# A change to a kernel

A Trainium2 kernel in Tile for eight cores. Each change is traced through the code before it is run; then its result is given, and at the end why.

## The inputs

From the reference program:

~~~python
kernel_name = 'mk_vit_tower_d2_tok_img1024_r4_e45bf7'
~~~

The reference program's inputs, by name, type and shape, before any split over the cores:

~~~text
x: bfloat16 [32, 3, 96, 96]
L0_tok_W_lin: bfloat16 [256, 768]
L0_tok_b_lin: bfloat16 [256]
L0_tok_class_token: bfloat16 [1, 1, 256]
L0_tok_position_embeddings: bfloat16 [1, 37, 256]
L0_attn_wq: bfloat16 [16, 64, 256]
L0_attn_wk: bfloat16 [16, 64, 256]
L0_attn_wv: bfloat16 [16, 64, 256]
L0_attn_wo: bfloat16 [256, 1024]
L0_ffn_w1: bfloat16 [256, 1024]
L0_ffn_b1: bfloat16 [1024]
L0_ffn_w2: bfloat16 [1024, 256]
L0_ffn_b2: bfloat16 [256]
L1_attn_Wq: bfloat16 [256, 1024]
L1_attn_Wk: bfloat16 [256, 1024]
L1_attn_Wv: bfloat16 [256, 1024]
L1_attn_Wo: bfloat16 [1024, 256]
L1_attn_bo: bfloat16 [256]
L1_ffn_gate_weight: bfloat16 [8, 256]
L1_ffn_w1: bfloat16 [8, 1024, 256]
L1_ffn_b1: bfloat16 [8, 1024]
L1_ffn_w2: bfloat16 [8, 256, 1024]
L1_ffn_b2: bfloat16 [8, 256]
~~~

## The kernel

This version passes the check below. Parts that the changes do not touch are left out, as marked.

~~~python
import numpy as np
import ml_dtypes
import concourse.bass as bass
from concourse import mybir
BF = mybir.dt.bfloat16
F16 = mybir.dt.float16
F32 = mybir.dt.float32
ALU = mybir.AluOpType
ACTF = mybir.ActivationFunctionType
AX = mybir.AxisListType
RG = [list(range(8))]
CORES = ("core_a", "core_b", "hbm")
NT = 148
S = 37
NEG = -8.0e9
KSEL = 9472 - 6144 + 1
NIT = 5
MAGIC = 49152.0
MAGIC4 = 3145728.0
GRPF = ((0, 2), (2, 3), (5, 3))
BACT = (0,)
FILL = (6, 8, 2, 2, 2, 6, 8, 6, 3, 2, 3)
GRP3 = ((0, 3), (3, 3), (6, 2))
def input_shard_spec():
    return {
        "x": (CORES, None, None, None),
        "L0_attn_wq": (CORES, None, None),
        "L0_attn_wk": (CORES, None, None),
        "L0_attn_wv": (CORES, None, None),
        "L0_attn_wo": (None, CORES),
        "L1_ffn_w1": (CORES, None, None),
        "L1_ffn_w2": (CORES, None, None),
    }
def _bf(a):
    return np.ascontiguousarray(a).astype(ml_dtypes.bfloat16)
def _consts():
    ident = np.eye(128, dtype=np.float32)
# ... lines 38 to 41 left out
    masks = np.zeros((128, 37), np.float32)
    par2 = np.zeros((128, 2), np.float32)
    for b in (0, 64):
        for q in range(37):
            masks[b + q, q + 1:] = NEG
            par2[b + q, b // 64] = 1.0
    tsel = np.zeros((8, 8, NT), np.float32)
    for j in range(8):
        tsel[j, j, :] = 1.0
    f32c = np.zeros((128, 16 + NIT), np.float32)
    for p in range(128):
        f32c[p, p // 8] = 1.0
    for i in range(NIT):
        f32c[:, 16 + i] = (np.arange(128) // 8 + 1) * 2.0 / 17.0 ** (i + 1)
    return dict(
        c0=_bf(np.concatenate([ident, np.pad(selpos, ((0, 89), (0, 0))), masks, par2], axis=1)),
        tsel=_bf(tsel.reshape(8, -1)), f32c=f32c)
def kernel(tc, ins, outs):
    nc = tc.nc
    ET = mybir.EngineType
    with tc.manual_schedule(engines={ET.PE, ET.DVE, ET.Activation}):
        _body(tc, nc, ins, outs)
def _body(tc, nc, ins, outs):
    out = outs[0]
    K = _consts()
    dr = {n: nc.inline_tensor(a, name="kc_" + n) for n, a in K.items()}
    with tc.sbuf_pool(name="sb", bufs=1) as sb:
        def T(shape, dt, name):
            return sb.tile(shape, dt, name=name)
        cmA = tc.sbuf_pool(name="sbA", bufs=1)
        sbA = cmA.__enter__()
        def TA(shape, dt, name):
            return sbA.tile(shape, dt, name=name)
        warm = T([1, 4], F32, "warm")
# ... lines 76 to 82 left out
        V_ = nc.vector
        A_ = nc.scalar
# ... lines 85 to 87 left out
        A_.dma_start(out=c0[:], in_=dr["c0"][:, :])
        nc.sync.dma_start(out=xr[:], in_=ins["x"].rearrange("b c (hp p) w -> (b c hp) (p w)", p=16))
        A_.dma_start(out=wsn[:, 1, :], in_=ins["L0_attn_wk"].rearrange("h e d -> (h e) d"))
# ... lines 91 to 97 left out
        ident = c0[:, 0:128]
        selpos = c0[:, 128:202]
        masks = c0[:, 202:239]
        par2 = c0[:, 239:241]
        e1n = TA([128, 8, 256], BF, "e1n")
        e2n = T([128, 2, 1024], BF, "e2n")
        fw1 = T([128, 2, 1024], BF, "fw1")
        fw2 = T([128, 8, 256], BF, "fw2")
        XT = TA([128, 6, NT], BF, "XT")
# ... lines 107 to 111 left out
        onesh = T([128, 128], F16, "onesh")
        nc.gpsimd.memset(onesh[:], 1.0)
        bm4 = T([128, 3], F32, "bm4")
# ... lines 115 to 120 left out
        QT = T([128, 8, 176], BF, "QT")
        KT = T([128, 8, 176], BF, "KT")
# ... lines 123 to 125 left out
        PT = [T([128, 8, 2, 64], BF, f"PT{i}") for i in range(2)]
# ... lines 127 to 129 left out
        tsel = T([128, 8, NT], BF, "tsel")
        nc.gpsimd.memset(tsel[:], 0.0)
        fb1 = T([128, 128], BF, "fb1")
        nc.gpsimd.memset(fb1[:], 0.0)
        eb1 = T([128, 8, 128], BF, "eb1")
        nc.gpsimd.memset(eb1[:], 0.0)
        rows = T([1, 2, 256], BF, "rows")
        gw = T([8, 256], BF, "gw")
        eb2 = T([8, 256], BF, "eb2")
        fcst = T([128, 16 + NIT], F32, "fcst")
        grp = fcst[:, 0:16]
        w1l = [T([128, 2, 1024], BF, "L1" + n) for n in ("Wq", "Wk", "Wv")]
        wo1 = T([128, 8, 256], BF, "L1Wo")
        def later_loads():
            L = nc.sync.dma_start
            for t in (e1n[0:1, 0, 0:1], e2n[0:1, 0, 0:1], fw1[0:1, 0, 0:1], fw2[0:1, 0, 0:1]):
                V_.memset(t, 0.0)
            L(out=e1n[:], in_=ins["L1_ffn_w1"][0].rearrange("(t p) d -> p t d", p=128))
            L(out=fw1[:], in_=ins["L0_ffn_w1"].rearrange("(t p) d -> p t d", p=128))
            L(out=e2n[:], in_=ins["L1_ffn_w2"][0].rearrange("(t p) d -> p t d", p=128))
            L(out=tsel[0:8].rearrange("p a b -> p (a b)"), in_=dr["tsel"][:, :])
            L(out=fb1[0:8, :], in_=ins["L0_ffn_b1"].rearrange("(t p) -> t p", p=128))
            L(out=rows[:, 0, :], in_=ins["L0_ffn_b2"][:].unsqueeze(0))
            L(out=fw2[:], in_=ins["L0_ffn_w2"].rearrange("(t p) d -> p t d", p=128))
            L(out=gw[:], in_=ins["L1_ffn_gate_weight"][:, :])
            for n, t in zip(("Wq", "Wk", "Wv"), w1l):
                L(out=t[:], in_=ins["L1_attn_" + n].rearrange("(t p) d -> p t d", p=128))
            L(out=wo1[:], in_=ins["L1_attn_Wo"].rearrange("(t p) d -> p t d", p=128))
            L(out=rows[:, 1, :], in_=ins["L1_attn_bo"][:].unsqueeze(0))
            L(out=eb1[0:8, :, :], in_=ins["L1_ffn_b1"].rearrange("e (t p) -> t e p", p=128))
            L(out=fcst[:], in_=dr["f32c"][:, :])
            L(out=eb2[:], in_=ins["L1_ffn_b2"][:, :])
        wlT = T([128, 6, 256], BF, "wlT")
        wsT = T([128, 1024], BF, "wsT")
# ... lines 164 to 168 left out
        E2 = T([128, 8, 2048], BF, "E2")
# ... lines 170 to 175 left out
        V = [T([128, 16, 65], BF, f"V{t}") for t in range(2)]
# ... lines 177 to 183 left out
        OT = [[T([128, 4, 74], BF, f"OT{t}{i}") for i in range(2)] for t in range(2)]
        Lraw = T([8, NT], F32, "Lraw")
        Ln = T([128, NT], F32, "Ln")
        Lall = T([128, 8, NT], F32, "Lall")
# ... lines 188 to 196 left out
        invB = T([128, 1], F32, "invB")
        def cp(eng, o, i):
            if eng is A_:
                A_.copy(o, i)
            else:
                eng.tensor_copy(o, i)
        with tc.psum_pool(name="pd", bufs=1) as pd:
          scr = pd.tile([128, 512], F32, name="scr")
          def fill(n, w=512):
              for _ in range(n):
                  nc.tensor.matmul(scr[:, 0:w], lhsT=wide[:, 0:128], rhs=wide[:, 0:w], start=True, stop=True, skip_group_check=True)
          with tc.psum_pool(name="pp", bufs=7) as pp:
            def PS(name="ps"):
                return pp.tile([128, 512], F32, tag="ps", name=name)
            def PSB(name="psb"):
                return pp.tile([128, 1024], BF, tag="ps", name=name)
# ... lines 213 to 253 left out
            for t in range(2):
                o = h0[t][0:74, 0:256]
                for ft in range(6):
                    nc.tensor.matmul(o, lhsT=XT[:, ft, 74 * t:74 * t + 74], rhs=wlT[:, ft, :], start=False, stop=(ft == 5))
            def ln_stats(t, src):
                V_.bn_stats(st[t][:], src)
                V_.bn_aggr(mv[t][:], st[t][:])
                V_.tensor_scalar(ve[t][:], mv[t][:, 1:2], 1e-5, None, op0=ALU.add)
                nc.gpsimd.tensor_tensor(rstd[t][:], ve[t][:], mhalf[0:74, :], op=ALU.pow)
            def ln_finish(srcs, pad=False):
                p = PSB()
                for t in range(2):
                    V_.tensor_scalar(xn[t][:], srcs[t], mv[t][:, 0:1], rstd[t][:], op0=ALU.subtract, op1=ALU.mult)
                    for k in range(2):
                        nc.tensor.transpose(p[:, k * NT + t * 74:k * NT + t * 74 + 74], xn[t][:, k * 128:(k + 1) * 128], ident[0:74, 0:74])
                V_.tensor_copy(xnT[:, :, :], p[:, 0:2 * NT].rearrange("p (k n) -> p k n", k=2))
                if pad:
                    A_.copy(xnP[:, :, :, 0:37], p[:, 0:2 * NT].rearrange("p (k i s) -> p k i s", k=2, i=4))
            def attention(l, wq, wk, wv, wo, bo, mid):
                for g, (t0, n) in enumerate(GRP3):
                    for wt, dst, eng in ((wq, QT, A_), (wk, KT, V_)):
                        p = PS()
                        for j in range(n):
                            for k in range(2):
                                nc.tensor.matmul(p[:, j * NT:(j + 1) * NT], lhsT=wt(k, t0 + j), rhs=xnT[:, k, :], start=(k == 0), stop=(k == 1))
                        cp(eng, dst[:, t0:t0 + n, 0:NT], p[:, 0:n * NT].rearrange("p (a b) -> p a b", a=n))
                def vproj(pair, n, eng):
                    p = PS("pv")
                    for k in range(2):
                        nc.tensor.matmul(p[:, :], lhsT=xnP[:, k, 2 * pair:2 * pair + 2, :].rearrange("p a b -> p (a b)"), rhs=wv(k, n), start=(k == 0), stop=(k == 1))
                    cp(eng, V[pair][:, n * 8:n * 8 + 8, 0:64], p[:, :].rearrange("p (h e) -> p h e", h=8))
                def scores(pair):
                    ps = []
                    for ip in range(2):
                        img = pair * 2 + ip
                        p = PS("psc")
                        pv3 = p[:, 0:296].rearrange("p (a b) -> p a b", a=8)
                        if l == 0:
                            nc.tensor.matmul(pv3, lhsT=ident, rhs=masks.unsqueeze(1).to_broadcast([128, 8, 37]), start=True, stop=False, skip_group_check=True)
                        for par in range(2):
                            b = par * 64
                            for hp in range(8):
                                nc.tensor.matmul(p[b:b + 64, hp * 37:hp * 37 + 37], lhsT=QT[b:b + 64, hp, img * 37:img * 37 + 64],
                                                 rhs=KT[b:b + 64, hp, img * 37:img * 37 + 37], start=(l == 1 and hp == 0), stop=False, skip_group_check=True)
                        V_.tensor_reduce(negm[:, img, :], pv3, axis=AX.X, op=ALU.max, negate=True)
                        ps.append(pv3)
                    return ps
                def soft(pair, ps):
                    for ip in range(2):
                        nc.tensor.matmul(ps[ip], lhsT=ident, rhs=negm[:, pair * 2 + ip, :].unsqueeze(2).to_broadcast([128, 8, 37]), start=False, stop=True, skip_group_check=True)
                        A_.activation(Pm[pair][:, :, ip, 0:37], ps[ip], ACTF.Exp, scale=0.125)
                def ptr(pair, eng):
                    p = PSB("ppt")
                    for hp in range(8):
                        nc.tensor.transpose(p[:, hp * 128:hp * 128 + 128], Pm[pair][:, hp, :, :].rearrange("p a b -> p (a b)"), ident)
                    cp(eng, PT[pair][:, :, :, 0:37], p[:, :].rearrange("p (h i q) -> p h i q", h=8, i=2)[:, :, :, 0:37])
                def pv(pair):
                    work = []
                    for h0_, n in ((0, 4), (4, 6), (10, 6)):
                        pso = PS("pso")
                        pv3 = pso[:, 0:n * 65].rearrange("p (h e) -> p h e", h=n)
                        for ip in range(2):
                            b = ip * 64
                            for j in range(n):
                                hd = h0_ + j
                                nc.tensor.matmul(pso[b:b + 64, j * 65:j * 65 + 65], lhsT=PT[pair][b:b + 37, hd // 2, hd % 2, :], rhs=V[pair][b:b + 37, hd, :],
                                                 start=True, stop=True, skip_group_check=True)
                        if h0_ == 0:
                            A_.copy(Og[pair][:], pv3)
                            pv3 = Og[pair][:]
                        work.append((h0_, n, pv3))
                    o3 = On[pair][:].rearrange("p a b c -> p (a b) c")
                    def rec(i):
                        h0_, n, pv3 = work[i]
                        V_.reciprocal(rsum[i][:, pair, 0:n], pv3[:, :, 64])
                    def mul(i, eng):
                        h0_, n, pv3 = work[i]
                        eng.tensor_tensor((Op[pair][:] if i == 0 else o3[:, h0_:h0_ + n, :]), pv3[:, :, 0:64], rsum[i][:, pair, 0:n].unsqueeze(2).to_broadcast([128, n, 64]), op=ALU.mult)
                    rec(1)
                    rec(0)
                    mul(0, nc.gpsimd)
                    mul(1, V_)
                    rec(2)
                    mul(2, V_)
                def otr(pair):
                    for i, eng in ((1, V_), (0, A_)):
                        pT = PSB("pT")
                        for j in range(4):
                            hp = i * 4 + j
                            src = Op[pair][:, 2 * hp:2 * hp + 2, :].rearrange("p a b -> p (a b)") if hp < 2 else On[pair][:, hp, :, :].rearrange("p a b -> p (a b)")
                            nc.tensor.transpose(pT[:, j * 128:j * 128 + 128], src, ident)
                        cp(eng, OT[pair][i][:].rearrange("p h (i s) -> p h i s", i=2), pT[:, 0:512].rearrange("p (h i s) -> p h i s", h=4, i=2)[:, :, :, 0:37])
                def proj(t):
                    p = PS("po")
                    o = p[0:74, 0:256]
                    if bo is not None:
                        nc.tensor.matmul(o, lhsT=ones[0:1, 0:74], rhs=bo, start=True, stop=False)
                    for j, hp in enumerate((4, 5, 6, 7, 0, 1, 2, 3)):
                        nc.tensor.matmul(o, lhsT=OT[t][hp // 4][:, hp % 4, :], rhs=wo(hp), start=(j == 0 and bo is None), stop=(j == 7))
                    V_.tensor_tensor(h[t][:], h[t][:], o, op=ALU.add)
                    ln_stats(t, h[t][:])
                vproj(0, 0, A_)
                fill(FILL[8])
                p0 = scores(0)
                p1 = scores(1)
                vproj(0, 1, A_)
                vproj(1, 0, V_)
                soft(0, p0)
                vproj(1, 1, V_)
                soft(1, p1)
                fill(FILL[2])
                ptr(0, V_)
                fill(FILL[3])
                pv(0)
                ptr(1, A_)
                m0 = mid(0)
                pv(1)
                m1 = mid(1)
                otr(0)
                proj(0)
                otr(1)
                fill(FILL[4])
                proj(1)
                for m in (m0, m1):
                    if m:
                        m()
                A_.activation(warm[:, 2:3], OT[1][0][0:1, 0, 0:1], ACTF.Gelu if l == 0 else ACTF.Gelu_apprx_tanh)
            for t in range(2):
                ln_stats(t, h0[t][0:74, 0:256])
            fill(FILL[1])
            ln_finish([h0[0][0:74, 0:256], h0[1][0:74, 0:256]], True)
            for t in range(2):
                A_.copy(h[t][:], h0[t][0:74, 0:256])
            def tre1(k):
                p = PSB()
                for t in range(8):
                    nc.tensor.transpose(p[:, t * 128:t * 128 + 128], e1n[:, t, k * 128:(k + 1) * 128], ident)
                return lambda: A_.copy(e1T[:, k, :], p[:, :])
            def tre2(i):
                p = PSB()
                for j in range(4):
                    for dt in range(2):
                        nc.tensor.transpose(p[:, j * 256 + dt * 128:j * 256 + dt * 128 + 128], e2n[:, dt, (i * 4 + j) * 128:(i * 4 + j + 1) * 128], ident)
                A_.copy(e2T[:, i * 4:i * 4 + 4, :].rearrange("p a b -> p (a b)"), p[:, :])
# ... lines 398 to 405 left out
            cmA.__exit__(None, None, None)
            cmF = tc.sbuf_pool(name="sbF", bufs=1, reuse_waits="tile")
            sbF = cmF.__enter__()
            yb = sbF.tile([128, 8, NT], BF, name="yb")
            GR = []
            for g, (t0, n) in enumerate(GRPF):
# ... lines 412 to 417 left out
                W = n * NT
                GR.append((t0, n, p, W) + tuple(sbF.tile([128, W], F32, name=f"{nm}{g}") for nm in ("xq", "w", "u", "g0", "g1")))
# ... lines 420 to 422 left out
            def f1(g):
                t0, n, p, W, xq, w, u, g0, g1 = GR[g]
                if g == 1:
                    A_.activation(xq[:], p[:, 0:W], ACTF.Identity, bias=bm4[:, 2:3])
                else:
                    V_.tensor_scalar(xq[:], p[:, 0:W], MAGIC, None, op0=ALU.add)
                V_.tensor_scalar(w[:], xq[:], MAGIC + 0.125, MAGIC4, op0=ALU.subtract, op1=ALU.add)
            def f2(g):
                t0, n, p, W, xq, w, u, g0, g1 = GR[g]
                A_.activation(g0[:], w[:], ACTF.Gelu, bias=bm4[:, 0:1])
                A_.activation(g1[:], w[:], ACTF.Gelu, bias=bm4[:, 1:2])
            def fu(g):
                t0, n, p, W, xq, w, u, g0, g1 = GR[g]
                if g < 2:
                    V_.scalar_tensor_tensor(u[:], w[:], MAGIC4 - MAGIC, xq[:], op0=ALU.subtract, op1=ALU.subtract)
                else:
                    nc.gpsimd.tensor_scalar(u[:], w[:], MAGIC4 - MAGIC, None, op0=ALU.subtract)
                    nc.gpsimd.tensor_tensor(u[:], u[:], xq[:], op=ALU.subtract)
            def f3(g):
                t0, n, p, W, xq, w, u, g0, g1 = GR[g]
                yv = yb[:, t0:t0 + n, :].rearrange("p a b -> p (a b)")
                return [lambda: (V_ if g < 2 else nc.gpsimd).tensor_tensor(xq[:], g1[:], g0[:], op=ALU.subtract),
                        lambda: V_.scalar_tensor_tensor(w[:], u[:], -4.0, xq[:], op0=ALU.mult, op1=ALU.mult),
                        lambda: V_.tensor_tensor(xq[:], w[:], g0[:], op=ALU.add),
                        lambda: V_.tensor_scalar(yv, xq[:], MAGIC, MAGIC, op0=ALU.add, op1=ALU.subtract)]
            def mmf2(g):
                t0, n = GR[g][:2]
                for t in range(2):
                    for j in range(t0, t0 + n):
                        nc.tensor.matmul(pf[t][0:74, 0:256], lhsT=yb[:, j, t * 74:t * 74 + 74], rhs=fw2[:, j, :], start=False, stop=(j == 7))
            f1(0)
            fu(0)
            f1(1)
            f2(0)
            f1(2)
            f2(1)
            fu(2)
            a, b, c = f3(0), f3(1), f3(2)
            a[0]()
            fu(1)
            f2(2)
            c[0]()
            tre2(0)
            tre2(1)
            with tc.collective(replica_groups=RG, shared_outs=[E2[:]], sems=1, stream="w") as cc:
                (r1,) = cc.sems
                cc.remote_dma_broadcast_einops(E2[:], e2T[:].rearrange("p a b -> p (a b)"), remote_sem=r1, repeat="R p f -> S p R f")
                cc.wait_inc(r1, 16, acquire=[E2[:]])
            fill(FILL[6])
            for f in (a[1], b[0], a[2], b[1], a[3]):
                f()
            mmf2(0)
            fill(FILL[9])
            for f in (b[2], c[1], b[3]):
                f()
            mmf2(1)
            fill(FILL[10])
            A_.activation(warm[:, 3:4], GR[2][8][0:1, 0:1], ACTF.Exp)
            c[2]()
            c[3]()
            mmf2(2)
            fo = [sbF.tile([74, 256], F32, name=f"fo{t}") for t in range(2)]
            for t in range(2):
                A_.activation(fo[t][:], pf[t][0:74, 0:256], ACTF.Identity, bias=bm4[0:74, 2:3])
                V_.scalar_tensor_tensor(h[t][:], fo[t][:], MAGIC, h[t][:], op0=ALU.subtract, op1=ALU.add)
                ln_stats(t, h[t][:])
            cmF.__exit__(None, None, None)
            p = PSB()
            for k in range(2):
                nc.tensor.transpose(p[:, k * 8:k * 8 + 8], gw[:, k * 128:(k + 1) * 128], ident[0:8, 0:8])
            A_.copy(gws[:], p[:, 0:16].rearrange("p (k e) -> p k e", k=2))
            A_.activation(gsq[:], gw[:], ACTF.Square, accum_out=gss[:])
            A_.activation(gsh[:], gss[:], ACTF.Copy, scale=1.01)
            p = PS()
            nc.tensor.matmul(p[0:1, 0:8], lhsT=gsh[:], rhs=ident[0:8, 0:8], start=True, stop=True)
            V_.tensor_reduce(gmx[:], p[0:1, 0:8], axis=AX.X, op=ALU.max)
            nc.tensor.matmul(p[:, 16:17], lhsT=ones[0:1, :], rhs=gmx[:], start=True, stop=True, skip_group_check=True)
            A_.activation(bnd[:], p[:, 16:17], ACTF.Copy, scale=272.0, bias=1e-30)
            p = PSB()
            for t in range(8):
                nc.tensor.transpose(p[:, t * 8:t * 8 + 8], eb1n[:, t * 128:(t + 1) * 128], ident[0:8, 0:8])
            A_.copy(eb1T[:], p[:, 0:64])
            fill(FILL[7])
            ln_finish([h[0][:], h[1][:]], True)
            for k in range(2):
                nc.gpsimd.tensor_copy(gwT[:, k, :, :], gws[:, k, :].unsqueeze(1).to_broadcast([128, 16, 8]))
            nc.gpsimd.tensor_tensor(invB[:], bnd[:], mhalf[:, 0:1], op=ALU.pow)
            attention(1, lambda k, t: w1l[0][:, k, t * 128:(t + 1) * 128], lambda k, t: w1l[1][:, k, t * 128:(t + 1) * 128],
                      lambda k, n: w1l[2][:, k, n * 512:(n + 1) * 512], lambda hp: wo1[:, hp, :], rows[0:1, 1, :], lambda i: None)
            fill(FILL[7])
            ln_finish([h[0][:], h[1][:]])
            p = PS()
            for k in range(2):
                nc.tensor.matmul(p[:, 0:NT], lhsT=gwT[:, k, :, :].rearrange("p a b -> p (a b)"), rhs=xnT[:, k, :], start=(k == 0), stop=(k == 1))
            V_.tensor_scalar(Ln[:], p[:, 0:NT], invB[:], None, op0=ALU.mult)
            A_.copy(Lraw[:], p[0:8, 0:NT])
        with tc.collective(replica_groups=RG, shared_outs=[Lall[:]], sems=1, stream="l") as cc:
            (r1,) = cc.sems
            cc.remote_dma_broadcast_einops(Lall[:], Ln[:], remote_sem=r1, repeat="R p f -> S p R f")
            cc.wait_inc(r1, 16, acquire=[Lall[:]])
        cmB = tc.sbuf_pool(name="sbB", bufs=1, reuse_waits="tile")
        sbB = cmB.__enter__()
        def TB(shape, dt, name):
            return sbB.tile(shape, dt, name=name)
        hT = [TB([128, 8, NT], BF, f"hT{e}") for e in range(8)]
        junk = TB([128, 8 * NT], BF, "junk")
        j16 = TB([128, 16], F32, "j16")
        cnt = TB([128, 1], F32, "cnt")
        sc = TB([128, 16], F16, "sc")
        nst = TB([128, 1], F32, "nst")
        lo = TB([128, 1], F32, "lo")
        tb = TB([128, 1], F32, "tb")
        thr = TB([128, 1], F32, "thr")
        gT = TB([8, NT], BF, "gT")
        Gbc = TB([128, 8, NT], BF, "Gbc")
        z = [TB([128, 2, NT], BF, f"z{e}") for e in range(4)]
        zg = [TB([128, NT], BF, f"zg{e}") for e in range(2)]
        res = TB([74, 2, 256], BF, "res")
        fin = [TB([74, 8, 256], BF, f"fin{t}") for t in range(2)]
        with tc.psum_pool(name="pm", bufs=1, reuse_waits="tile") as pm, tc.psum_pool(name="pg", bufs=2, reuse_waits="tile") as pg, tc.psum_pool(name="pm2", bufs=5, reuse_waits="tile") as pm2:
            fo2 = pm.tile([128, 512], F32, name="fo2")
            pc = pg.tile([128, 512], F32, tag="g", name="pc")
            def mm1(e, grp3):
                t0, n = grp3
                p = pm2.tile([128, 512], F32, tag="h", name="ph")
                pv = p[:, 0:n * NT].rearrange("p (a b) -> p a b", a=n)
                pe = t0 not in BACT
                if pe:
                    nc.tensor.matmul(pv, lhsT=eb1[:, e, :], rhs=tsel[:, t0:t0 + n, :], start=True, stop=False, skip_group_check=True)
                for j in range(n):
                    for k in range(2):
                        nc.tensor.matmul(p[:, j * NT:(j + 1) * NT], lhsT=E1[:, e, k * 1024 + (t0 + j) * 128:k * 1024 + (t0 + j + 1) * 128], rhs=xnT[:, k, :], start=(not pe and k == 0), stop=(k == 1), skip_group_check=True)
                if pe:
                    A_.activation(hT[e][:, t0:t0 + n, :], pv, ACTF.Gelu_apprx_tanh)
                else:
                    for j in range(n):
                        A_.activation(hT[e][:, t0 + j, :], p[:, j * NT:(j + 1) * NT], ACTF.Gelu_apprx_tanh, bias=eb1T[:, (t0 + j) * 8 + e:(t0 + j) * 8 + e + 1])
            ys = {}
            def mm2(e):
                y = pm2.tile([128, 512], F32, tag="h", name="y")
                ys[e] = y
                for dt in range(2):
                    for t in range(8):
                        nc.tensor.matmul(y[:, dt * NT:(dt + 1) * NT], lhsT=E2[:, e, t * 256 + dt * 128:t * 256 + dt * 128 + 128], rhs=hT[e][:, t, :], start=(t == 0), stop=(t == 7))
            def gated(e):
                for dt in range(2):
                    for t in range(8):
                        nc.tensor.matmul(yg[dt][:, 0:NT], lhsT=E2[:, e, t * 256 + dt * 128:t * 256 + dt * 128 + 128], rhs=hT[e][:, t, :], start=(e == 4 and t == 0), stop=(e == 7 and t == 7))
            todo = [(mm1, e, g) for e in range(8) for g in GRP3] + [(mm2, e) for e in range(4)]
            def run(k):
                for _ in range(min(k, len(todo))):
                    f, *a = todo.pop(0)
                    f(*a)
            RUN = (9, 5, 5, 5, 2)
            run(RUN[0])
            V_.memset(lo[:], -1.0)
            V_.tensor_scalar(thr[:], fcst[:, 16:17], 1.0, None, op0=ALU.subtract)
            for i in range(NIT):
                step = 2.0 / 17.0 ** (i + 1)
                V_.tensor_scalar(junk[:], Lall[:].rearrange("p a b -> p (a b)"), thr[:], None, op0=ALU.is_ge, op1=ALU.add, accum_out=cnt[:])
                V_.tensor_scalar(sc[:], grp, cnt[:], None, op0=ALU.mult)
                if i:
                    run(RUN[i])
                nc.tensor.matmul(pc[:, i * 16:i * 16 + 16], lhsT=onesh[:, :], rhs=sc[:], start=True, stop=True)
                if i + 1 < NIT:
                    V_.tensor_tensor(tb[:], lo[:], fcst[:, 17 + i:18 + i], op=ALU.add)
                V_.tensor_scalar(j16[:], pc[:, i * 16:i * 16 + 16], KSEL - 0.5, None, op0=ALU.is_ge, op1=ALU.add, accum_out=nst[:])
                if i + 1 < NIT:
                    V_.scalar_tensor_tensor(thr[:], nst[:], step, tb[:], op0=ALU.mult, op1=ALU.add)
                V_.scalar_tensor_tensor(lo[:], nst[:], step, lo[:], op0=ALU.mult, op1=ALU.add)
            run(1)
            V_.tensor_scalar(lo[:], lo[:], 1.0 / 17.0 ** (NIT + 1), None, op0=ALU.subtract)
            V_.scalar_tensor_tensor(gT[:], Ln[0:8, :], lo[0:8, :], Lraw[:], op0=ALU.is_ge, op1=ALU.mult)
            for i, (e0, n) in enumerate(((4, 3), (0, 2), (7, 1), (2, 2))):
                p = pg.tile([128, 512], F32, tag="g", name="pgt")
                for j in range(n):
                    nc.tensor.matmul(p[:, j * NT:(j + 1) * NT], lhsT=tsel[0:8, e0 + j, 0:128], rhs=gT[:], start=True, stop=True)
                cp(V_ if i == 0 else A_, Gbc[:, e0:e0 + n, :], p[:, 0:n * NT].rearrange("p (a b) -> p a b", a=n))
                if i == 1:
                    run(99)
                    for t in range(2):
                        nc.tensor.matmul(fo2[0:74, t * 256:(t + 1) * 256], lhsT=gT[:, t * 74:(t + 1) * 74], rhs=eb2[:, :], start=(t == 0), stop=False, skip_group_check=True)
            def gate(e):
                V_.tensor_tensor(z[e][:], ys[e][:, 0:2 * NT].rearrange("p (a b) -> p a b", a=2), Gbc[:, e, :].unsqueeze(1).to_broadcast([128, 2, NT]), op=ALU.mult)
            def gateh(e):
                V_.tensor_tensor(hT[e][:], hT[e][:], Gbc[:, e, :].unsqueeze(1).to_broadcast([128, 8, NT]), op=ALU.mult)
            def acc(zt, last=False):
                for t in range(2):
                    for dt in range(2):
                        nc.tensor.matmul(fo2[0:74, t * 256 + dt * 128:t * 256 + dt * 128 + 128], lhsT=zt[dt][:, t * 74:t * 74 + 74], rhs=ident, start=False, stop=last, skip_group_check=True)
            yg = [pm2.tile([128, 512], F32, tag="h", name=f"yg{dt}") for dt in range(2)]
            for e in range(4):
                gateh(e + 4)
                gate(e)
            for e in range(4):
                gated(e + 4)
                acc([z[e][:, dt, :] for dt in range(2)])
            V_.tensor_copy(zg[0][:], yg[0][:, 0:NT])
            A_.copy(zg[1][:], yg[1][:, 0:NT])
            acc([zg[dt][:] for dt in range(2)], True)
            for t in range(2):
                V_.tensor_tensor(res[:, t, :], h[t][:], fo2[0:74, t * 256:(t + 1) * 256], op=ALU.add)
        with tc.collective(replica_groups=RG, shared_outs=[fin[t][:] for t in range(2)], sems=2, stream="l") as cc:
            for t in range(2):
                cc.remote_dma_broadcast_einops(fin[t][:], res[:, t, :], remote_sem=cc.sems[t], repeat="R p f -> S p R f")
# ... lines 628 to 634 left out
~~~

## The check

Each version is built for the chip and then run in the instruction-level simulator with its race detector on. The run must end, and the outputs must be finite and agree with the reference within bounds. A version can fail by a data race, a semaphore race, a deadlock, NaN or inf, wrong values, a read of memory that it has not written, or a refusal by the build. The simulator fills memory that was never written with NaN and refuses most reads of bytes that still belong to an earlier tile. Tile gives a tile its slot at its first write; tiles of one tag take their slots in the order in which the code first writes them, while other ready work may be reordered; a deadlock over slots is found when the kernel is built.

## Change 1, to the kernel above

~~~diff
--- before.py
+++ after.py
@@ -18,8 +18,8 @@
 MAGIC = 49152.0
 MAGIC4 = 3145728.0
 GRPF = ((0, 2), (2, 3), (5, 3))
-BACT = (0,)
-FILL = (6, 8, 2, 2, 2, 6, 8, 6, 3, 2, 3)
+BACT = ((0, 3, 6),) * 6 + ((0, 6),) * 2
+FILL = (6, 8, 0, 2, 2, 6, 8, 8, 0, 2, 3)
 GRP3 = ((0, 3), (3, 3), (6, 2))
 def input_shard_spec():
     return {
@@ -48,14 +48,23 @@
     tsel = np.zeros((8, 8, NT), np.float32)
     for j in range(8):
         tsel[j, j, :] = 1.0
-    f32c = np.zeros((128, 16 + NIT), np.float32)
+    offs = np.arange(128)[:, None] // 8 + 1
+    tab = np.zeros((128, NIT + 1, 17), np.float32)
+    for i in range(NIT):
+        tab[:, i, 0:16] = 2.0 / 17.0 ** (i + 1)
+    off = [offs[:, 0] * 2.0 / 17.0 ** (i + 1) for i in range(NIT)]
+    tab[:, 0, 16] = -1.0 + off[1]
+    tab[:, NIT, 0] = -1.0 + off[0]
+    for i in range(1, NIT):
+        nxt = off[i + 1] if i + 1 < NIT else np.full(128, -2e-7)
+        tab[:, NIT, i] = nxt - off[i]
+    g17 = np.zeros((128, 2, 17), np.float16)
     for p in range(128):
-        f32c[p, p // 8] = 1.0
-    for i in range(NIT):
-        f32c[:, 16 + i] = (np.arange(128) // 8 + 1) * 2.0 / 17.0 ** (i + 1)
+        g17[p, 0, p // 8] = 1.0
+    g17[:, 1, 16] = 64.0
     return dict(
         c0=_bf(np.concatenate([ident, np.pad(selpos, ((0, 89), (0, 0))), masks, par2], axis=1)),
-        tsel=_bf(tsel.reshape(8, -1)), f32c=f32c)
+        tsel=_bf(tsel.reshape(8, -1)), f32c=tab.reshape(128, -1), g17=g17.reshape(128, -1))
 def kernel(tc, ins, outs):
     nc = tc.nc
     ET = mybir.EngineType
@@ -136,8 +145,8 @@
         rows = T([1, 2, 256], BF, "rows")
         gw = T([8, 256], BF, "gw")
         eb2 = T([8, 256], BF, "eb2")
-        fcst = T([128, 16 + NIT], F32, "fcst")
-        grp = fcst[:, 0:16]
+        fcst = T([128, NIT + 1, 17], F32, "fcst")
+        g17 = T([128, 2, 17], F16, "g17")
         w1l = [T([128, 2, 1024], BF, "L1" + n) for n in ("Wq", "Wk", "Wv")]
         wo1 = T([128, 8, 256], BF, "L1Wo")
         def later_loads():
@@ -157,7 +166,8 @@
             L(out=wo1[:], in_=ins["L1_attn_Wo"].rearrange("(t p) d -> p t d", p=128))
             L(out=rows[:, 1, :], in_=ins["L1_attn_bo"][:].unsqueeze(0))
             L(out=eb1[0:8, :, :], in_=ins["L1_ffn_b1"].rearrange("e (t p) -> t e p", p=128))
-            L(out=fcst[:], in_=dr["f32c"][:, :])
+            L(out=fcst[:].rearrange("p a b -> p (a b)"), in_=dr["f32c"][:, :])
+            L(out=g17[:].rearrange("p a b -> p (a b)"), in_=dr["g17"][:, :])
             L(out=eb2[:], in_=ins["L1_ffn_b2"][:, :])
         wlT = T([128, 6, 256], BF, "wlT")
         wsT = T([128, 1024], BF, "wsT")
@@ -282,14 +292,17 @@
                     for k in range(2):
                         nc.tensor.matmul(p[:, :], lhsT=xnP[:, k, 2 * pair:2 * pair + 2, :].rearrange("p a b -> p (a b)"), rhs=wv(k, n), start=(k == 0), stop=(k == 1))
                     cp(eng, V[pair][:, n * 8:n * 8 + 8, 0:64], p[:, :].rearrange("p (h e) -> p h e", h=8))
-                def scores(pair):
+                def sbank(img):
+                    p = PS("psc")
+                    if l == 0:
+                        nc.tensor.matmul(p[:, 0:296].rearrange("p (a b) -> p a b", a=8), lhsT=ident, rhs=masks.unsqueeze(1).to_broadcast([128, 8, 37]), start=True, stop=False, skip_group_check=True)
+                    return p
+                def scores(pair, banks):
                     ps = []
                     for ip in range(2):
                         img = pair * 2 + ip
-                        p = PS("psc")
+                        p = banks[img]
                         pv3 = p[:, 0:296].rearrange("p (a b) -> p a b", a=8)
-                        if l == 0:
-                            nc.tensor.matmul(pv3, lhsT=ident, rhs=masks.unsqueeze(1).to_broadcast([128, 8, 37]), start=True, stop=False, skip_group_check=True)
                         for par in range(2):
                             b = par * 64
                             for hp in range(8):
@@ -343,37 +356,40 @@
                             src = Op[pair][:, 2 * hp:2 * hp + 2, :].rearrange("p a b -> p (a b)") if hp < 2 else On[pair][:, hp, :, :].rearrange("p a b -> p (a b)")
                             nc.tensor.transpose(pT[:, j * 128:j * 128 + 128], src, ident)
                         cp(eng, OT[pair][i][:].rearrange("p h (i s) -> p h i s", i=2), pT[:, 0:512].rearrange("p (h i s) -> p h i s", h=4, i=2)[:, :, :, 0:37])
-                def proj(t):
-                    p = PS("po")
-                    o = p[0:74, 0:256]
-                    if bo is not None:
+                po = []
+                def proj(t, half):
+                    if half == 0:
+                        po.append(PS("po"))
+                    o = po[t][0:74, 0:256]
+                    if bo is not None and half == 0:
                         nc.tensor.matmul(o, lhsT=ones[0:1, 0:74], rhs=bo, start=True, stop=False)
-                    for j, hp in enumerate((4, 5, 6, 7, 0, 1, 2, 3)):
-                        nc.tensor.matmul(o, lhsT=OT[t][hp // 4][:, hp % 4, :], rhs=wo(hp), start=(j == 0 and bo is None), stop=(j == 7))
-                    V_.tensor_tensor(h[t][:], h[t][:], o, op=ALU.add)
-                    ln_stats(t, h[t][:])
-                vproj(0, 0, A_)
-                fill(FILL[8])
-                p0 = scores(0)
-                p1 = scores(1)
-                vproj(0, 1, A_)
-                vproj(1, 0, V_)
+                    for hp in ((4, 5, 6, 7), (0, 1, 2, 3))[half]:
+                        nc.tensor.matmul(o, lhsT=OT[t][hp // 4][:, hp % 4, :], rhs=wo(hp), start=(hp == 4 and bo is None), stop=(hp == 3))
+                    if half:
+                        V_.tensor_tensor(h[t][:], h[t][:], o, op=ALU.add)
+                        ln_stats(t, h[t][:])
+                banks = [sbank(i) for i in range(4)]
+                p0 = scores(0, banks)
+                p1 = scores(1, banks)
                 soft(0, p0)
-                vproj(1, 1, V_)
+                vproj(0, 0, V_)
                 soft(1, p1)
-                fill(FILL[2])
+                vproj(0, 1, V_)
                 ptr(0, V_)
+                vproj(1, 0, A_)
+                ptr(1, A_)
+                vproj(1, 1, A_)
                 fill(FILL[3])
                 pv(0)
-                ptr(1, A_)
+                pv(1)
                 m0 = mid(0)
-                pv(1)
                 m1 = mid(1)
                 otr(0)
-                proj(0)
+                proj(0, 0)
                 otr(1)
-                fill(FILL[4])
-                proj(1)
+                proj(0, 1)
+                proj(1, 0)
+                proj(1, 1)
                 for m in (m0, m1):
                     if m:
                         m()
@@ -436,12 +452,11 @@
                 if g < 2:
                     V_.scalar_tensor_tensor(u[:], w[:], MAGIC4 - MAGIC, xq[:], op0=ALU.subtract, op1=ALU.subtract)
                 else:
-                    nc.gpsimd.tensor_scalar(u[:], w[:], MAGIC4 - MAGIC, None, op0=ALU.subtract)
-                    nc.gpsimd.tensor_tensor(u[:], u[:], xq[:], op=ALU.subtract)
+                    V_.scalar_tensor_tensor(u[:], w[:], MAGIC4 - MAGIC, xq[:], op0=ALU.subtract, op1=ALU.subtract)
             def f3(g):
                 t0, n, p, W, xq, w, u, g0, g1 = GR[g]
                 yv = yb[:, t0:t0 + n, :].rearrange("p a b -> p (a b)")
-                return [lambda: (V_ if g < 2 else nc.gpsimd).tensor_tensor(xq[:], g1[:], g0[:], op=ALU.subtract),
+                return [lambda: (nc.gpsimd if g else V_).tensor_tensor(xq[:], g1[:], g0[:], op=ALU.subtract),
                         lambda: V_.scalar_tensor_tensor(w[:], u[:], -4.0, xq[:], op0=ALU.mult, op1=ALU.mult),
                         lambda: V_.tensor_tensor(xq[:], w[:], g0[:], op=ALU.add),
                         lambda: V_.tensor_scalar(yv, xq[:], MAGIC, MAGIC, op0=ALU.add, op1=ALU.subtract)]
@@ -456,11 +471,12 @@
             f2(0)
             f1(2)
             f2(1)
+            a, b, c = f3(0), f3(1), f3(2)
+            fu(1)
+            a[0]()
+            b[0]()
+            f2(2)
             fu(2)
-            a, b, c = f3(0), f3(1), f3(2)
-            a[0]()
-            fu(1)
-            f2(2)
             c[0]()
             tre2(0)
             tre2(1)
@@ -469,24 +485,9 @@
                 cc.remote_dma_broadcast_einops(E2[:], e2T[:].rearrange("p a b -> p (a b)"), remote_sem=r1, repeat="R p f -> S p R f")
                 cc.wait_inc(r1, 16, acquire=[E2[:]])
             fill(FILL[6])
-            for f in (a[1], b[0], a[2], b[1], a[3]):
+            for f in (a[1], a[2], a[3], b[1]):
                 f()
             mmf2(0)
-            fill(FILL[9])
-            for f in (b[2], c[1], b[3]):
-                f()
-            mmf2(1)
-            fill(FILL[10])
-            A_.activation(warm[:, 3:4], GR[2][8][0:1, 0:1], ACTF.Exp)
-            c[2]()
-            c[3]()
-            mmf2(2)
-            fo = [sbF.tile([74, 256], F32, name=f"fo{t}") for t in range(2)]
-            for t in range(2):
-                A_.activation(fo[t][:], pf[t][0:74, 0:256], ACTF.Identity, bias=bm4[0:74, 2:3])
-                V_.scalar_tensor_tensor(h[t][:], fo[t][:], MAGIC, h[t][:], op0=ALU.subtract, op1=ALU.add)
-                ln_stats(t, h[t][:])
-            cmF.__exit__(None, None, None)
             p = PSB()
             for k in range(2):
                 nc.tensor.transpose(p[:, k * 8:k * 8 + 8], gw[:, k * 128:(k + 1) * 128], ident[0:8, 0:8])
@@ -502,11 +503,26 @@
             for t in range(8):
                 nc.tensor.transpose(p[:, t * 8:t * 8 + 8], eb1n[:, t * 128:(t + 1) * 128], ident[0:8, 0:8])
             A_.copy(eb1T[:], p[:, 0:64])
-            fill(FILL[7])
-            ln_finish([h[0][:], h[1][:]], True)
             for k in range(2):
                 nc.gpsimd.tensor_copy(gwT[:, k, :, :], gws[:, k, :].unsqueeze(1).to_broadcast([128, 16, 8]))
             nc.gpsimd.tensor_tensor(invB[:], bnd[:], mhalf[:, 0:1], op=ALU.pow)
+            fill(FILL[9])
+            for f in (b[2], c[1], b[3]):
+                f()
+            mmf2(1)
+            fill(FILL[10])
+            A_.activation(warm[:, 3:4], GR[2][8][0:1, 0:1], ACTF.Exp)
+            c[2]()
+            c[3]()
+            mmf2(2)
+            fo = [sbF.tile([74, 256], F32, name=f"fo{t}") for t in range(2)]
+            for t in range(2):
+                A_.activation(fo[t][:], pf[t][0:74, 0:256], ACTF.Identity, bias=bm4[0:74, 2:3])
+                V_.scalar_tensor_tensor(h[t][:], fo[t][:], MAGIC, h[t][:], op0=ALU.subtract, op1=ALU.add)
+                ln_stats(t, h[t][:])
+            cmF.__exit__(None, None, None)
+            fill(FILL[7])
+            ln_finish([h[0][:], h[1][:]], True)
             attention(1, lambda k, t: w1l[0][:, k, t * 128:(t + 1) * 128], lambda k, t: w1l[1][:, k, t * 128:(t + 1) * 128],
                       lambda k, n: w1l[2][:, k, n * 512:(n + 1) * 512], lambda hp: wo1[:, hp, :], rows[0:1, 1, :], lambda i: None)
             fill(FILL[7])
@@ -525,28 +541,25 @@
         def TB(shape, dt, name):
             return sbB.tile(shape, dt, name=name)
         hT = [TB([128, 8, NT], BF, f"hT{e}") for e in range(8)]
-        junk = TB([128, 8 * NT], BF, "junk")
-        j16 = TB([128, 16], F32, "j16")
-        cnt = TB([128, 1], F32, "cnt")
-        sc = TB([128, 16], F16, "sc")
-        nst = TB([128, 1], F32, "nst")
-        lo = TB([128, 1], F32, "lo")
-        tb = TB([128, 1], F32, "tb")
-        thr = TB([128, 1], F32, "thr")
+        junk = e2n[:].rearrange("p a b -> p (a b)")[:, 0:8 * NT]
+        j17 = TB([128, 17], F32, "j17")
+        cnt = [TB([128, 1], F16, f"cnt{i}") for i in range(NIT)]
+        thr = [TB([128, 1], F32, f"thr{i}") for i in range(NIT + 1)]
         gT = TB([8, NT], BF, "gT")
         Gbc = TB([128, 8, NT], BF, "Gbc")
         z = [TB([128, 2, NT], BF, f"z{e}") for e in range(4)]
         zg = [TB([128, NT], BF, f"zg{e}") for e in range(2)]
         res = TB([74, 2, 256], BF, "res")
         fin = [TB([74, 8, 256], BF, f"fin{t}") for t in range(2)]
-        with tc.psum_pool(name="pm", bufs=1, reuse_waits="tile") as pm, tc.psum_pool(name="pg", bufs=2, reuse_waits="tile") as pg, tc.psum_pool(name="pm2", bufs=5, reuse_waits="tile") as pm2:
-            fo2 = pm.tile([128, 512], F32, name="fo2")
-            pc = pg.tile([128, 512], F32, tag="g", name="pc")
+        with tc.psum_pool(name="pm", bufs=1, reuse_waits="tile") as pm, tc.psum_pool(name="py", bufs=4, reuse_waits="tile") as py, tc.psum_pool(name="pm2", bufs=3, reuse_waits="tile") as pm2:
+            pc = pm.tile([128, 512], F32, tag="c", name="pc")
+            for i in range(NIT):
+                nc.tensor.matmul(pc[:, i * 17:i * 17 + 17], lhsT=onesh[:, :], rhs=g17[:, 1, :], start=(i == 0), stop=False, skip_group_check=True)
             def mm1(e, grp3):
                 t0, n = grp3
                 p = pm2.tile([128, 512], F32, tag="h", name="ph")
                 pv = p[:, 0:n * NT].rearrange("p (a b) -> p a b", a=n)
-                pe = t0 not in BACT
+                pe = t0 not in BACT[e]
                 if pe:
                     nc.tensor.matmul(pv, lhsT=eb1[:, e, :], rhs=tsel[:, t0:t0 + n, :], start=True, stop=False, skip_group_check=True)
                 for j in range(n):
@@ -558,50 +571,49 @@
                     for j in range(n):
                         A_.activation(hT[e][:, t0 + j, :], p[:, j * NT:(j + 1) * NT], ACTF.Gelu_apprx_tanh, bias=eb1T[:, (t0 + j) * 8 + e:(t0 + j) * 8 + e + 1])
             ys = {}
-            def mm2(e):
-                y = pm2.tile([128, 512], F32, tag="h", name="y")
-                ys[e] = y
-                for dt in range(2):
-                    for t in range(8):
-                        nc.tensor.matmul(y[:, dt * NT:(dt + 1) * NT], lhsT=E2[:, e, t * 256 + dt * 128:t * 256 + dt * 128 + 128], rhs=hT[e][:, t, :], start=(t == 0), stop=(t == 7))
+            def mm2(e, dt):
+                if dt == 0:
+                    ys[e] = py.tile([128, 512], F32, tag="y", name="y")
+                y = ys[e]
+                for t in range(8):
+                    nc.tensor.matmul(y[:, dt * NT:(dt + 1) * NT], lhsT=E2[:, e, t * 256 + dt * 128:t * 256 + dt * 128 + 128], rhs=hT[e][:, t, :], start=(t == 0), stop=(t == 7))
             def gated(e):
                 for dt in range(2):
                     for t in range(8):
                         nc.tensor.matmul(yg[dt][:, 0:NT], lhsT=E2[:, e, t * 256 + dt * 128:t * 256 + dt * 128 + 128], rhs=hT[e][:, t, :], start=(e == 4 and t == 0), stop=(e == 7 and t == 7))
-            todo = [(mm1, e, g) for e in range(8) for g in GRP3] + [(mm2, e) for e in range(4)]
-            def run(k):
-                for _ in range(min(k, len(todo))):
-                    f, *a = todo.pop(0)
+            todo = []
+            for o in ("e0", "e1", "y0", "e2", "y1", "e3", "y2", "e4", "y3", "e5"):
+                k = int(o[1])
+                if o[0] == "e":
+                    todo += [(456 if g[1] == 3 else 304, mm1, (k, g)) for g in GRP3]
+                else:
+                    todo += [(608, mm2, (k, dt)) for dt in range(2)]
+            clock = [150]
+            def run_to(t):
+                while todo and clock[0] < t:
+                    d, f, a = todo.pop(0)
                     f(*a)
-            RUN = (9, 5, 5, 5, 2)
-            run(RUN[0])
-            V_.memset(lo[:], -1.0)
-            V_.tensor_scalar(thr[:], fcst[:, 16:17], 1.0, None, op0=ALU.subtract)
+                    clock[0] += d
+            V_.tensor_scalar(thr[0][:], fcst[:, NIT, 0:1], 0.0, None, op0=ALU.add)
             for i in range(NIT):
-                step = 2.0 / 17.0 ** (i + 1)
-                V_.tensor_scalar(junk[:], Lall[:].rearrange("p a b -> p (a b)"), thr[:], None, op0=ALU.is_ge, op1=ALU.add, accum_out=cnt[:])
-                V_.tensor_scalar(sc[:], grp, cnt[:], None, op0=ALU.mult)
+                V_.tensor_scalar(junk, Lall[:].rearrange("p a b -> p (a b)"), thr[i][:], None, op0=ALU.is_ge, op1=ALU.add, accum_out=cnt[i][:])
+                run_to(4750 + 1950 * i)
+                nc.tensor.matmul(pc[:, i * 17:i * 17 + 17], lhsT=cnt[i][:].to_broadcast([128, 128]), rhs=g17[:, 0, :], start=False, stop=True, skip_group_check=True)
                 if i:
-                    run(RUN[i])
-                nc.tensor.matmul(pc[:, i * 16:i * 16 + 16], lhsT=onesh[:, :], rhs=sc[:], start=True, stop=True)
-                if i + 1 < NIT:
-                    V_.tensor_tensor(tb[:], lo[:], fcst[:, 17 + i:18 + i], op=ALU.add)
-                V_.tensor_scalar(j16[:], pc[:, i * 16:i * 16 + 16], KSEL - 0.5, None, op0=ALU.is_ge, op1=ALU.add, accum_out=nst[:])
-                if i + 1 < NIT:
-                    V_.scalar_tensor_tensor(thr[:], nst[:], step, tb[:], op0=ALU.mult, op1=ALU.add)
-                V_.scalar_tensor_tensor(lo[:], nst[:], step, lo[:], op0=ALU.mult, op1=ALU.add)
-            run(1)
-            V_.tensor_scalar(lo[:], lo[:], 1.0 / 17.0 ** (NIT + 1), None, op0=ALU.subtract)
-            V_.scalar_tensor_tensor(gT[:], Ln[0:8, :], lo[0:8, :], Lraw[:], op0=ALU.is_ge, op1=ALU.mult)
-            for i, (e0, n) in enumerate(((4, 3), (0, 2), (7, 1), (2, 2))):
-                p = pg.tile([128, 512], F32, tag="g", name="pgt")
-                for j in range(n):
+                    V_.tensor_tensor(fcst[:, i, 16:17], thr[i][:], fcst[:, NIT, i:i + 1], op=ALU.add)
+                V_.scalar_tensor_tensor(j17[:], pc[:, i * 17:i * 17 + 17], KSEL - 0.5, fcst[:, i, :], op0=ALU.is_ge, op1=ALU.mult, accum_out=thr[i + 1][:])
+            run_to(1e9)
+            V_.scalar_tensor_tensor(gT[:], Ln[0:8, :], thr[NIT][0:8, :], Lraw[:], op0=ALU.is_ge, op1=ALU.mult)
+            fo2 = pm.tile([128, 512], F32, tag="c", name="fo2")
+            for i, e0 in enumerate((4, 0, 6, 2)):
+                p = pm2.tile([128, 512], F32, tag="h", name="pgt")
+                for j in range(2):
                     nc.tensor.matmul(p[:, j * NT:(j + 1) * NT], lhsT=tsel[0:8, e0 + j, 0:128], rhs=gT[:], start=True, stop=True)
-                cp(V_ if i == 0 else A_, Gbc[:, e0:e0 + n, :], p[:, 0:n * NT].rearrange("p (a b) -> p a b", a=n))
-                if i == 1:
-                    run(99)
-                    for t in range(2):
-                        nc.tensor.matmul(fo2[0:74, t * 256:(t + 1) * 256], lhsT=gT[:, t * 74:(t + 1) * 74], rhs=eb2[:, :], start=(t == 0), stop=False, skip_group_check=True)
+                cp(V_ if i == 0 else A_, Gbc[:, e0:e0 + 2, :], p[:, 0:2 * NT].rearrange("p (a b) -> p a b", a=2))
+            for t in range(2):
+                nc.tensor.matmul(fo2[0:74, t * 256:(t + 1) * 256], lhsT=gT[:, t * 74:(t + 1) * 74], rhs=eb2[:, :], start=(t == 0), stop=False, skip_group_check=True)
+            for g in GRP3:
+                mm1(6, g)
             def gate(e):
                 V_.tensor_tensor(z[e][:], ys[e][:, 0:2 * NT].rearrange("p (a b) -> p a b", a=2), Gbc[:, e, :].unsqueeze(1).to_broadcast([128, 2, NT]), op=ALU.mult)
             def gateh(e):
@@ -610,13 +622,22 @@
                 for t in range(2):
                     for dt in range(2):
                         nc.tensor.matmul(fo2[0:74, t * 256 + dt * 128:t * 256 + dt * 128 + 128], lhsT=zt[dt][:, t * 74:t * 74 + 74], rhs=ident, start=False, stop=last, skip_group_check=True)
-            yg = [pm2.tile([128, 512], F32, tag="h", name=f"yg{dt}") for dt in range(2)]
             for e in range(4):
-                gateh(e + 4)
+                if e < 3:
+                    gateh(e + 4)
                 gate(e)
-            for e in range(4):
-                gated(e + 4)
-                acc([z[e][:, dt, :] for dt in range(2)])
+            yg = [py.tile([128, 512], F32, tag="y", name=f"yg{dt}") for dt in range(2)]
+            gated(4)
+            for g in GRP3:
+                mm1(7, g)
+            gateh(7)
+            acc([z[0][:, dt, :] for dt in range(2)])
+            gated(5)
+            acc([z[1][:, dt, :] for dt in range(2)])
+            gated(6)
+            acc([z[2][:, dt, :] for dt in range(2)])
+            acc([z[3][:, dt, :] for dt in range(2)])
+            gated(7)
             V_.tensor_copy(zg[0][:], yg[0][:, 0:NT])
             A_.copy(zg[1][:], yg[1][:, 0:NT])
             acc([zg[dt][:] for dt in range(2)], True)
~~~

### Trace

1. Inventory in diff order.
 - `BACT`, `FILL`: a per-expert tuple, and new filler counts.
 - `_consts`: `f32c` becomes [128, 6·17] and `g17` (fp16, [128, 2·17]) is added. Tiles `fcst`, `g17` and two loads follow.
 - `attention`: `sbank`, mask matmuls hoisted, `vproj` after the scores, `proj` split in halves. All use tag "ps", 7 slots.
 - FFN: `fu(2)` goes to VectorE, `b[0]` to GpSimd, and the `gw`/`eb1n` block moves before `mmf2(1)`.
 - Tail: `junk` aliases `e2n`; `cnt`, `thr` become lists; PSUM pools are `pm` 1, `py` 4, `pm2` 3.
 - Search: a 17-column `pc` with one fused instruction per trip. `mm2` is split by `dt`, and experts 6 and 7 are delayed.

2. Constants. `off[i]` has indices 0 to 4. `tab[:, NIT, i]` for i = 1..4 uses `off[i + 1]` up to `off[4]`, then -2e-7. Row 5, columns 0..4 and column 16 of row 0 are all set. Column 16 of rows 1..4 starts at 0 and is written by `V_.tensor_tensor(fcst[:, i, 16:17], ...)` before the trip reads `fcst[:, i, :]`. The new names reach DRAM through `for n, a in K.items()`. Load shapes are 102 fp32 and 34 fp16 columns on both sides. Part of `_consts` is left out, but the printed return names both arrays.

3. Scores. Does hoisting four banks before `vproj` break an accumulation? For l = 0 the mask matmul has `start=True` over all 128 partitions, and the later QK matmuls use `start=(l == 1 and hp == 0)`, so they add. For l = 1 nothing is written in `sbank`; the first write for par 0 clears quadrants 0-1 and for par 1 quadrants 2-3. The Trainium skill's PSUM page gives the zero region as bank by written quadrants, so the two halves do not clear each other.

4. Slots of tag "ps" in attention. Four banks live, then `vproj(0, 0)` is a fifth. ScalarE order is exp ×4, `vproj(1, 0)`, `ptr(1)`, `vproj(1, 1)`, `Og` copies; VectorE order is four reduces, `vproj(0, 0)`, `vproj(0, 1)`, `ptr(0)`, reciprocals. Each evacuation needs only PE work already issued.
 `pv(0)` and `pv(1)` take 3 + 3 slots, freed by `Og` copies and `mul`. Two `mid` tiles may be held until `m()`. Then `po[0]`, two `pT` of `otr(1)` and `po[1]` make 2 + 1 + 2 + 1 = 6, within 7. No engine waits for a later entry of its own queue.

5. `proj` halves. `proj(0, 0)` appends `po[0]` and starts with the bias row or `hp == 4`. `proj(0, 1)` runs hp 0..3 and stops at 3. Between them only `otr(1)` runs, in other banks, so `po[0]`'s bits survive. `proj(1, 0)` appends `po[1]` before its use. `h[t]` is updated only for `half == 1`.

6. FFN order. `b[0]` overwrites `xq` of group 1, which `fu(1)` reads; `fu(1)` is now first. `c[0]` overwrites `xq` of group 2 after `fu(2)`. Inputs `g0`, `g1` come from `f2(1)` and `f2(2)`, both earlier. VectorE then runs a1, a2, a3, b1, later b2, c1, b3, c2, c3: each group keeps 0,1,2,3. `mmf2(0)` follows a3, `mmf2(1)` b3, `mmf2(2)` c3. The fused `fu(2)` computes (w - c) - xq, exactly what the two GpSimd lines computed, and all GpSimd operands are SBUF.

7. Moved gate block. It needs three "ps" tiles while the two `pf` accumulators are held; the `GR` banks are freed by `f1`, so slots remain. `gmx` is reduced on VectorE after b1 and before b2, needing only `gsh` from ScalarE. `pf` lies in other banks. `gwT` and `invB` are written before their uses after attention 1.

8. `junk`. The slice of `e2n` is 1184 of 2048 bf16 columns, and `Lall` flattened is 8·148 = 1184. `e2n` comes from `T`, in the pool that stays open, and its last readers are the `tre2` transposes. The tracked write-after-read orders the overwrite.

9. `pc` initialisation. For i = 0 `start=True` clears the bank; for i = 1..4 `start=False` on columns 17i..17i+16, whose bits are clear, so they overwrite. Value: ones times `g17[:, 1, :]` gives 0 in columns 0..15 and 128·64 = 8192 in column 16. Counting matmuls then add, with `g17[:, 0, 16]` equal to 0. Column 16 stays 8192 ≥ 3328.5, so its comparison is always 1.

10. Threshold by hand. `thr[0]` = -1 + off0. Trip 0: `thr[1]` = n0·step0 - 1 + off1 = lo1 + off1. Trip 1: column 16 becomes lo1 + off2, so `thr[2]` = lo2 + off2. Trip 4: column 16 is lo4 - 2e-7, so `thr[5]` = lo5 - 2e-7. The previous slack was 1/17^6, about 4e-8. Is 2e-7 too loose? The last step is 2/17^5, about 1.4e-6, so the slack is a seventh of a step and covers a few fp32 roundings near 6e-8. The same set should be selected, barring a logit inside that sliver.

11. Operand legality. `cnt[i]` is fp16 and receives `accum_out`. The largest count is 1184, below 2048, so the value is exact. The skill's vector page gives fp32 internal compute. Whether the builder objects to an fp16 accumulator output is not decided by a printed line, and lines 76 to 82 are left out; this stays a residual risk. The matmul has fp16 on both sides, with a zero-step stationary. The fused instruction has one PSUM input, `pc`, and one SBUF input, which the PSUM page allows. Its `accum_out` must sum along the row; the code depends on it, and `j17` is not read.

12. Banks: 1 + 4 + 3 = 8. `fo2` shares tag "c" with `pc`. Its first write uses `gT`, which depends on `thr[5]`, hence on the last read of `pc`; the slot wait is already met.

13. `todo`: e0..e5 and y0..y3. y0 follows e2, and y3 follows e4, so every `hT[e]` is written first. `clock` only splits the list, and `run_to(1e9)` empties it. In `mm2`, dt 1's `start` clears the bank's bits after dt 0 finished, and data stays. `py` holds exactly four `y`.

14. End. `Gbc` pairs 4, 0, 6, 2 cover all eight. The fourth `pgt` needs a "h" slot freed by ScalarE or VectorE copies already issued. `yg` takes tag "y" after `gate(0..3)` are issued; VectorE reaches those after `gateh(4..6)`, and `hT[6]` comes from `mm1(6)`, ahead of `gated(4)` on PE. `mm1(7)` precedes `gateh(7)`, which precedes `gated(7)`. `yg` starts at e = 4 and stops at e = 7; `fo2` starts once, and `last` only sets stop.

15. `BACT[e]`: for e ≤ 5 all groups take the bias from `eb1T[:, (t0 + j) * 8 + e]`, and matmuls start at k = 0 with `not pe`. Starting j = 1 clears bits only after j = 0 ended. For e = 6, 7 group 3 keeps the `eb1` row matmul.

16. Weighing. No fault was found. The riskiest new access is the fp16 `accum_out=cnt[i][:]`, closed numerically by the 1184 limit but only partly as a builder question. The next is the `fcst[:, i, 16:17]` rewrite, closed by the trip algebra of step 10. The expected result is a pass, with a build refusal as the main alternative.

Verdict before the run: it passes the check (chance of passing: 75 in 100).

### Result

The version passed the check.

## Why change 1 passed

A near version read memory that it had not written, or went out of bounds:

~~~text
concourse.bass_interp.WorkerFailure: Worker process crashed during simulation: 1 (exit code 1), 2 (exit code 1), 3 (exit code 1), 4 (exit code 1), 5 (exit code 1), 6 (exit code 1), 7 (exit code 1), 8 (exit code 1)
Worker 1 raised RuntimeError: Attempt to read data for sbuf tensor hT7_1222 (id: 118) accessed memory that's potentially conflicting with
- g11_728 (line 435, id: 103)
- xq2_737 (line 435, id: 104)
~~~

From that version to this one:

~~~diff
--- before.py
+++ after.py
@@ -624,5 +624,6 @@
                         nc.tensor.matmul(fo2[0:74, t * 256 + dt * 128:t * 256 + dt * 128 + 128], lhsT=zt[dt][:, t * 74:t * 74 + 74], rhs=ident, start=False, stop=last, skip_group_check=True)
             for e in range(4):
-                gateh(e + 4)
+                if e < 3:
+                    gateh(e + 4)
                 gate(e)
             yg = [py.tile([128, 512], F32, tag="y", name=f"yg{dt}") for dt in range(2)]
@@ -630,4 +631,5 @@
             for g in GRP3:
                 mm1(7, g)
+            gateh(7)
             acc([z[0][:, dt, :] for dt in range(2)])
             gated(5)
~~~

The easiest place to break was the moment expert 7's gating runs. In this version `mm1(7, g)` moves to after `gated(4)`, so `hT[7]` gets its first write there. `gateh(7)` reads and rewrites `hT[7]` in place, so it must be traced after that write.

Tile gives a tile its slot at its first write. The near version ran `gateh(e + 4)` for every e, so at e = 3 it read `hT[7]` before any `mm1(7, g)` had been traced. Its message fits that: the read of `hT7_1222` met bytes that conflict with `g11_728` and `xq2_737`. Those names match the `g1` and `xq` tiles of the `GR` groups in the closed pool `sbF`, whose space `sbB` evidently reuses.

The passing version has `if e < 3:` around the early call and `gateh(7)` directly after `mm1(7, g)`. VectorE's read then depends on ScalarE's write of `hT[7]`, and `gated(7)` on PE comes after both. `gateh(4)` to `gateh(6)` stay early safely: `run_to(1e9)` empties the list with e4 and e5, and `mm1(6, g)` stands before the loop.

On a chip. No chip run of this version is shown, and a pass in the simulator leaves that open.

The trace in hindsight. The forecast was right. Step 14 decided it: "`mm1(7)` precedes `gateh(7)`, which precedes `gated(7)`", the order the near version lacked, though step 16 ranked other accesses as riskier.

Step 15 stands: "for e ≤ 5 all groups take the bias from `eb1T" and "group 3 keeps the `eb1` row matmul". `BACT[e]` holds starts 0, 3, 6 for e ≤ 5, so the first holds; for e = 6, 7 it is (0, 6), and the group starting at 3 keeps the row matmul, so both are true.

Step 13 is false where it says "y0 follows e2": `todo` is built from `"e0", "e1", "y0", "e2"`, so y0 follows e1 and comes before e2. Its conclusion holds, because y0 reads only `hT[0]`, which e0 writes earlier. Step 14 is loose in one place: the loop interleaves the calls, so VectorE reaches `gate(0)` before `gateh(5)` and `gateh(6)`, which does no harm.

Step 11 left the fp16 `accum_out` open as a builder question; the result settles that the builder accepts it and the values agree. Step 10's 2e-7 slack is settled only for the inputs drawn.

To carry over. When a tile's producing calls are moved later, check that every in-place or reading call on that tile still comes after its first write in code order, including calls made in a loop over a shifted index such as `gateh(e + 4)`.
